# A change to a kernel

A Trainium2 kernel in raw Bass. Each change is traced through the code before it is run; then its result is given, and at the end why.

## The inputs

From the reference program:

~~~python
kernel_name = 'mk_gnn_preln_d2_gnn_r32_623a99'
~~~

The reference program's inputs, by name, type and shape:

~~~text
x: float32 [3125, 64]
src: int32 [103125]
dst: int32 [103125]
edge_attr_64: float32 [103125, 64]
edge_weight: float32 [103125]
L0_gnn_We1: float32 [192, 64]
L0_gnn_be1: float32 [64]
L0_gnn_We2: float32 [64, 64]
L0_gnn_be2: float32 [64]
L0_gnn_We3: float32 [64, 64]
L0_gnn_be3: float32 [64]
L0_gnn_Wn1: float32 [128, 64]
L0_gnn_bn1: float32 [64]
L0_gnn_Wn2: float32 [64, 64]
L0_gnn_bn2: float32 [64]
L0_gnn_Wn3: float32 [64, 64]
L0_gnn_bn3: float32 [64]
L1_gnn_var_u: float32 [64, 8]
L1_gnn_var_c: float32 [8]
L1_gnn_var_w: float32 [8, 64, 64]
L1_gnn_var_b: float32 [64]
~~~

## The kernel

This version passes the check below. Parts that the changes do not touch are left out, as marked.

~~~python
from contextlib import ExitStack
import concourse.bass as bass
from concourse import mybir
F32 = mybir.dt.float32
I32 = mybir.dt.int32
BF16 = mybir.dt.bfloat16
ALU = mybir.AluOpType
ACT = mybir.ActivationFunctionType
AX_X = mybir.AxisListType.X
N = 3125
E = 103125
D = 64
M = 8
P = 125
NB = N // P
NT = E // P
TG = 3
NG = NT // TG
GE = TG * P
PAIRS = NG // 2
TRASH = N
LANES = 128
ROWS = N + 2 * P
IC = 75
NIC = NT // IC
DC = D + 1
# ... lines 27 to 32 stand in the diff
WP = WG * PARTS
ROUND = 1.5 * 2.0 ** 23
CB = 4
NCH = -(-NB // CB)
CW = CB * P
OB = 7
NOC = -(-NB // OB)
# ... lines 40 to 43 left out
HW = HV + 2 * LL
def chunk_blocks(c):
    return range(c * CB, min(NB, c * CB + CB))
def chunk_cols(c):
    return c * CW, min(N, c * CW + CW)
def out_blocks(c):
    return c * OB, min(NB, c * OB + OB)
def build_gnn(nc, a, out):
# ... lines 52 to 54 left out
    tB3 = nc.dram_tensor("table_dst_parts", (N * PARTS, D), BF16, kind="Internal").ap()
    tU3 = nc.dram_tensor("table_logit_src_parts", (N * PARTS, M), BF16, kind="Internal").ap()
# ... lines 57 to 62 left out
    tK = nc.dram_tensor("keys", (E + LL,), I32, kind="Internal").ap()
    sum0 = [nc.dram_tensor(f"sum0_{q}", (ROWS, DC), F32, kind="Internal").ap() for q in range(TG)]
    sum1 = [nc.dram_tensor(f"sum1_{q}", (ROWS, D), F32, kind="Internal").ap() for q in range(TG)]
    with ExitStack() as ctx:
        def sb(name, shape, dt=F32):
            return ctx.enter_context(nc.sbuf_tensor(name, shape, dt))
        def sem(name):
            return ctx.enter_context(nc.semaphore(name))
        bank = [ctx.enter_context(nc.psum_tensor(f"bank{k}", [128, 512], F32)) for k in range(8)]
# ... lines 72 to 81 left out
        wn2 = sb("wn2", [DC, D])
        wn3 = sb("wn3", [DC, D])
        w_z = sb("w_z", [DC, M, D])
        w_u = sb("w_u", [DC, 2 * M])
        vb = sb("vb", [P, D])
# ... lines 87 to 92 stand in the diff
        src_i = sb("src_i", [P, NT + RB * TG], I32)
        dst_i = sb("dst_i", [P, NT + RB * TG], I32)
        src_f = sb("src_f", [P, NT])
        dst_f = sb("dst_f", [P, NT])
        wgt = sb("wgt", [P, NT])
# ... lines 98 to 101 left out
        first_of = sb("first_of", [1, NG], I32)
        span = sb("span", [P, 4])
        flag = sb("flag", [1, 8])
        flag_i = sb("flag_i", [1, 2], I32)
        deg = sb("deg", [P, 2, NB])
        deg_up = sb("deg_up", [P, 2, NB])
        upto = sb("upto", [P, 3])
        start_i = sb("start_i", [LANES, NB], I32)
        key_own = sb("key_own", [P, NT])
        HK = sb("HK", [P, RB, TG, LL], I32)
# ... lines 112 to 118 stand in the diff
        hT = sb("hT", [DC, N])
        sT = sb("sT", [DC, N])
        nT2 = sb("nT2", [DC, N])
        ab = sb("ab", [P, 2, NB, D])
        smf = sb("sm", [LANES, NB * HW])
        urow = sb("urow", [P, NB, M])
        tab_a, tab_b = ab[:, 0], ab[:, 1]
        abf = ab[:].rearrange("p h b f -> p (h b f)")
        sq = tab_a
        sT_of = sT[:].rearrange("c (p b) -> c b p", b=NB)
# ... lines 129 to 134 stand in the diff
        rows = smf[:].rearrange("p (b f) -> p b f", b=NB)
        lists = rows[:, :, HV:HW]
        hv = rows[0:P, :, 0:HV]
        X = sb("X", [128, RB, TG, 2 * D])
        XT = sb("XT", [128, RB, GE])
        H1 = sb("H1", [DC, RB, GE])
        H2 = sb("H2", [P, RB, TG, DC])
        KBT = sb("KBT", [WP, RB, GE], I32)
        OD = sb("OD", [WP, GE])
        one_col = sb("one_col", [WP, 1])
        OT = sb("OT", [WP, RB, GE], BF16)
        BW = sb("BW", [WP, RB, D], BF16)
        OE = sb("OE", [P, RB, TG, WG])
        slot_s = sb("slot_s", [LANES, RB, TG], I32)
        G = sb("G", [LANES, RB, TG, HW])
# ... lines 150 to 153 left out
        R = sb("R", [DC, M, RB, WG])
        L = sb("L", [P, RB, TG, M])
        EX = sb("EX", [P, RB, TG, M])
# ... lines 157 to 161 left out
        slot_d = sb("slot_d", [P, 2, TG], I32)
        slot_c = sb("slot_c", [P, 2, TG], I32)
        Gf = G[0:P].rearrange("p j q f -> p (j q f)")
        KB = Gf[:, 0:2 * GE].bitcast(I32).rearrange("p (j e) -> p j e", j=2)
        S = Gf[:, 2 * GE:4 * GE].rearrange("p (j q e) -> p j q e", j=2, q=TG)
        SL = Gf[:, 4 * GE:5 * GE].rearrange("p (q e) -> p q e", q=TG)
        C = Gf[:, 5 * GE:5 * GE + 2 * TG * DC].rearrange("p (j q f) -> p j q f", j=2, q=TG)
# ... lines 169 to 173 left out
        zero = Zf[:, 0:(NB + 1) * DC].rearrange("p (b f) -> p b f", f=DC)
        key_w = Zf[0:IC, 0:2 * NIC * P].rearrange("p (c e t) -> p c e t", e=P, t=2)
        key_raw = found[0:IC].rearrange("p n t -> p (n t)")[:, 0:NIC * P].rearrange("p (c e) -> p c e", e=P)
        b_parts = G[0:P].rearrange("p j q f -> p (j q f)").bitcast(BF16)[:, 0:NB * PARTS * D].rearrange(
            "p (b k f) -> p b k f", k=PARTS, f=D)
        u_parts = sb("u_parts", [P, NB, PARTS, M], BF16)
        u_rest = sb("u_rest", [P, NB, M])
        key_int = h[0:IC].rearrange("p b f -> p (b f)")[:, 0:NIC * P].bitcast(I32).rearrange("p (c e) -> p c e", e=P)
# ... lines 182 to 184 left out
        const_ready = sem("const_ready")
# ... lines 186 to 191 left out
        tA_out = sem("tA_out")
# ... lines 193 to 198 left out
        gat_a = [[sem(f"gather{l}_a{j}") for j in range((RB, 2)[l])] for l in range(2)]
# ... lines 200 to 205 left out
        sum1_dve = sem("sum1_dve")
        sT_ready = sem("sT_ready")
        flag_ready = sem("flag_ready")
        proof_ready = sem("proof_ready")
        win_dve = sem("win_dve")
# ... lines 211 to 216 stand in the diff
        lists_in = sem("lists_in")
        yT_zero = sem("yT_zero")
        u_out, v_out, hv_out = sem("u_out"), sem("v_out"), sem("hv_out")
        b_split, b_out, u_split = sem("b_split"), sem("b_out"), sem("u_split")
# ... lines 221 to 226 left out
        f_T, f_XT, f_OT, f_h1, f_H1, f_h2, f_H2, f_OE, f_seg, f_acc, f_same = (
# ... lines 228 to 291 left out
        def over_groups(eng, body, depth=DEPTH):
            for s in range(2 * RB):
                body(s // RB, s % RB)
            with eng.Fori(2, TURNS) as t:
                for j in range(RB):
                    body(t, j)
            for s in range(TURNS * RB, NG + depth):
                body(s // RB, s % RB)
        def back(step, t, j, k):
            jk = (j - k) % RB
            tk = t + (j - k - jk) // RB
            if not isinstance(t, int) or 0 <= RB * tk + jk < NG:
                step(tk, jk)
        def over_pairs(eng, body, depth):
            for s in range(2 * RB):
                body(s // RB, s % RB, s // RB % 2)
            with eng.Fori(1, TURNS // 2) as i:
                for u in range(2):
                    for j in range(RB):
                        body(2 * i + u, j, u)
            for s in range(TURNS * RB, NG + depth):
                body(s // RB, s % RB, s // RB % 2)
        def back_pair(step, t, j, k, u):
            jk = (j - k) % RB
# ... lines 316 to 321 stand in the diff
                eng.wait_ge(counter, g + 1)
        def turns_done(eng, counter, t, j):
            if not isinstance(t, int) or t > 0:
                eng.wait_ge(counter, t)
        def load_flag(eng):
            eng.wait_ge(flag_ready, 1)
            return eng.value_load(flag_i[0:1, 0:1], min_val=0, max_val=1)
        def load_proof(eng):
            eng.wait_ge(proof_ready, 1)
# ... lines 331 to 337 stand in the diff
        @block.sync
        def _(sp):
            sp.dma_start(x[:], a["x"].rearrange(nodes, p=P)).then_inc(x_in, 16)
            sp.dma_start(rawi[:, 0], a["src"].rearrange("(c q p) -> q c p", q=IC, p=P)).then_inc(idx_in, 16)
            sp.dma_start(rawi[:, 1], a["dst"].rearrange("(c q p) -> q c p", q=IC, p=P)).then_inc(idx_in, 16)
            sp.dma_start(raw[:, 2], a["edge_weight"].rearrange("(c q p) -> q c p", q=IC, p=P)).then_inc(idx_in, 16)
            We1 = a["L0_gnn_We1"]
            loads = [
# ... lines 346 to 348 left out
                (w_ab[D:DC, 0:D], a["L0_gnn_be1"].unsqueeze(0)),
                (w2[0:D, :], a["L0_gnn_We2"]), (w2[D:DC, :], a["L0_gnn_be2"].unsqueeze(0)),
                (w3[0:D, :], a["L0_gnn_We3"]), (w3[D:DC, :], a["L0_gnn_be3"].unsqueeze(0)),
                (wn1h[0:D, :], a["L0_gnn_Wn1"][0:D, :]), (wn1h[D:DC, :], a["L0_gnn_bn1"].unsqueeze(0)),
                (wn1a[:], a["L0_gnn_Wn1"][D:2 * D, :]),
                (wn2[0:D, :], a["L0_gnn_Wn2"]), (wn2[D:DC, :], a["L0_gnn_bn2"].unsqueeze(0)),
                (wn3[0:D, :], a["L0_gnn_Wn3"]), (wn3[D:DC, :], a["L0_gnn_bn3"].unsqueeze(0)),
                (w_z[0:D], a["L1_gnn_var_w"].rearrange("m c d -> c m d")),
                (w_u[0:D, M:2 * M], a["L1_gnn_var_u"]), (w_u[D:DC, M:2 * M], a["L1_gnn_var_c"].unsqueeze(0)),
                (vb[:], a["L1_gnn_var_b"].partition_broadcast(P)),
            ]
            sp.wait_ge(pool_memset, 1)
            for dst, src in loads:
                sp.dma_start(dst, src).then_inc(weights_in, 16)
            done_act(sp, TABLES[-1])
            sp.dma_start(tA.rearrange(nodes, p=P), tab_a).then_inc(tA_out, 16)
            flag_ = load_flag(sp)
            with sp.If(flag_):
                def edges0w(t, j):
                    g = RB * t + j
                    done(sp, f_T, t, j, RB)
                    sp.dma_start(X[0:P, j, :, 0:D], edge_in[bass.ds(g * GE, GE), :].rearrange("(q p) f -> p q f", p=P)
# ... lines 371 to 373 left out
                    sp.dma_start(KBT[:, j, :], a["dst"][bass.ds(g * GE, GE)].partition_broadcast(WP)
                                 ).then_inc(kbt_load[0][j], 16)
                def tables0w(t, j):
                    g = RB * t + j
                    done(sp, f_same, t, j, RB)
                    sp.sem_inc(sp_go, 1)
                    keys = tK[bass.ds(g * GE + 1, GE + LL - 1)]
                    sp.dma_start(HK[:, j], bass.AP(keys.tensor, keys.offset, [[1, P], [P, TG], [1, LL]])
                                 ).then_inc(hk_load[j], 16)
                    done(sp, f_h1, t, j, RB)
# ... lines 384 to 393 stand in the diff
                sp.dma_start(tB3.rearrange("(p b k) f -> p b (k f)", p=P, k=PARTS),
                             b_parts.rearrange("p b k f -> p b (k f)")).then_inc(b_out, 16)
                sp.wait_ge(b_out, 16)
                sp.wait_ge(next_out, 32)
                over_groups(sp, lambda t, j: back(rows0w, t, j, 0))
            with sp.Else():
# ... lines 400 to 403 left out
                def rows0(i, j):
# ... lines 405 to 407 left out
                    sp.dma_start(X[0:P, j, :, 0:D], edge_in[bass.ds(g * GE, GE), :].rearrange("(q p) f -> p q f", p=P)
                                 ).then_inc(rows_in[0][j], 16)
                    sp.dma_start(KB[:, j, :], a["dst"][bass.ds(g * GE, GE)].partition_broadcast(P)
# ... lines 411 to 421 left out
            sp.wait_ge(lists_in, 16 * NB)
            for half, chunks in HALVES:
                b0, b1 = blocks_in(chunks)
                done_dve(sp, ("u", half))
                sp.dma_start(tH.rearrange(nodes, p=P)[:, b0:b1, :], rows[0:P, b0:b1, :]).then_inc(hv_out, 16)
            sp.wait_ge(u_split, 2 * PARTS - 1)
            sp.dma_start(tU3.rearrange("(p b k) m -> p b (k m)", p=P, k=PARTS),
                         u_parts[:].rearrange("p b k m -> p b (k m)")).then_inc(u_out, 16)
            def rows1w(t, j):
# ... lines 431 to 433 left out
                sp.dma_start(KBT[:, j, :], a["dst"][bass.ds(g * GE, GE)].partition_broadcast(WP)
# ... lines 435 to 437 left out
                first = sp.value_load(first_of[0:1, bass.ds(g, 1)], min_val=0, max_val=N - WG)
                sp.dma_start(UW[:, j, :], tU3[bass.ds(first * PARTS, WP), :]).then_inc(uw_load[j], 16)
# ... lines 440 to 444 left out
            with sp.Else():
# ... lines 446 to 450 left out
                for b in range(NB):
                    sp.wait_ge(z_act, b + 1)
                    sp.dma_start(tZrow.rearrange(nodes, p=P)[:, b, :], zrow[:, b % 2, :]).then_inc(z_out[b % 2], 16)
                def rows1(i, j):
                    g = 2 * i + j
                    sp.wait_ge(dve_g[1], g * DVE1 + D1_S)
                    sp.dma_start(KB[:, j, :], a["src"][bass.ds(g * GE, GE)].partition_broadcast(P)
# ... lines 458 to 466 left out
            for c in range(NOC):
                b0, b1 = out_blocks(c)
                sp.wait_ge(y_ready, c + 1)
                sp.dma_start(out.rearrange(nodes, p=P)[:, b0:b1, :], h[:, b0:b1, :]).then_inc(y_out, 16)
            sp.wait_ge(y_out, 16 * NOC)
        @block.gpsimd
        def _(pool):
            pool.memset(w_ab[:], 0.0)
            pool.memset(w_u[:], 0.0).then_inc(pool_memset, 1)
            pool.memset(ident[:], 0.0).then_inc(const_ready, 1)
            pool.wait_ge(const_ready, 1)
            pool.affine_select(out=ident[:], in_=ident[:], compare_op=ALU.not_equal, fill=1.0, base=0,
                               pattern=[[-1, 128]], channel_multiplier=1).then_inc(const_ready, 1)
            pool.wait_ge(const_ready, 2)
            pool.memset(tri[:], 1.0).then_inc(const_ready, 1)
            pool.wait_ge(const_ready, 3)
            pool.affine_select(out=tri[:], in_=tri[:], compare_op=ALU.is_gt, fill=0.0, base=0,
                               pattern=[[-1, P]], channel_multiplier=1).then_inc(const_ready, 1)
            pool.iota(trash[:], [[0, 1]], base=TRASH, channel_multiplier=1,
                      allow_small_or_imprecise_dtypes=True).then_inc(const_ready, 1)
            pool.iota(part[:], [[0, 1]], base=0, channel_multiplier=1,
# ... lines 488 to 493 stand in the diff
                    (src_i[:, NT:], 0), (sT[:], 0.0), (nT2[D:DC, :], 1.0),
                    (w_z[D:DC], 0.0), (R[:], 0.0), (filler[:], 1.0))):
                pool.wait_ge(const_ready, CONSTS - 11 + n)
                pool.memset(what, value).then_inc(const_ready, 1)
# ... lines 498 to 504 stand in the diff
            def gathers1w(t, j):
                done(pool, slots_ready[1], t, j)
                pool.sem_inc(pool_go, 1)
                for q in range(TG):
                    pool.indirect_dma_start(G[:, j, q, :], None, tH,
                                            bass.IndirectOffsetOnAxis(ap=slot_s[:, j, q:q + 1], axis=0)
                                            ).then_inc(g_gather[j], 16)
            def gathers(l, i, j):
# ... lines 513 to 515 left out
                for q in range(TG):
                    to_a = X[0:P, j, q, D:2 * D] if l == 0 else U[:, j, q, :]
                    to_b = Y[:, j, q, :] if l == 0 else Z[:, j, q, :]
                    pool.indirect_dma_start(to_a, None, tA if l == 0 else tU,
                                            bass.IndirectOffsetOnAxis(ap=slot_s[0:P, j, q:q + 1], axis=0)
                                            ).then_inc(gat_a[l][j], 16)
                    pool.indirect_dma_start(to_b, None, tB if l == 0 else tZrow,
                                            bass.IndirectOffsetOnAxis(ap=slot_d[:, j, q:q + 1], axis=0)
                                            ).then_inc(gat_b[l][j], 16)
                    if l == 1:
                        pool.indirect_dma_start(V[:, j, q, :], None, tV,
                                                bass.IndirectOffsetOnAxis(ap=slot_d[:, j, q:q + 1], axis=0)
                                                ).then_inc(gat_b[1][j], 16)
            def scatters(l, i, j):
# ... lines 530 to 535 left out
                for q in range(TG):
                    pool.indirect_dma_start((sum0, sum1)[l][q],
                                            bass.IndirectOffsetOnAxis(ap=slot_c[:, j, q:q + 1], axis=0),
# ... lines 539 to 548 left out
            pool.wait_ge(tA_out, 16)
# ... lines 550 to 562 left out
            for b in range(NB):
                pool.indirect_dma_start(lists[:, b, :], None, tE1,
                                        bass.IndirectOffsetOnAxis(ap=start_i[:, b:b + 1], axis=0)
# ... lines 566 to 573 left out
            with pool.Else():
# ... lines 575 to 578 left out
                for k in range(2):
                    pool.wait_ge(z_out[k], 16 * len(range(k, NB, 2)))
                by_pairs(1)
        @block.scalar
        def _(act):
# ... lines 584 to 587 left out
            def slots(l, i, j):
                g = 2 * i + j
                act.copy(slot_s[0:P, j, :], src_i[:, bass.ds(g * TG, TG)])
                act.copy(slot_d[:, j, :], dst_i[:, bass.ds(g * TG, TG)]).then_inc((slots_ready[0], slots_g)[l], 1)
# ... lines 592 to 597 left out
            act.wait_ge(const_ready, CONSTS)
# ... lines 599 to 609 left out
            def group0(i, j):
                g = 2 * i + j
                act.wait_ge(pe_g[0], (g + 2) * PE0 + P0_T)
                act.copy(XT[:, j, :], bank[j % 2][:, 0:GE]).then_inc(act_g[0], 1)
                slots(0, i + 1, j)
                act.wait_ge(pe_g[0], (g + 2) * PE0 + P0_H1)
                act.activation(H1[0:D, j, :], bank[2 + j % 2][0:D, 0:GE], ACT.Relu).then_inc(act_g[0], 1)
# ... lines 617 to 619 left out
            act.wait_ge(const_ready, CONSTS)
# ... lines 621 to 623 left out
            def edge_keys():
                act.wait_ge(keys_ready, 1)
                act.copy(key_int, key_raw).then_inc(keys_split, 1)
                act.wait_ge(keys_split, 1)
                act.dma_start(tK[0:E].rearrange("(c q p) -> q c p", q=IC, p=P), key_int).then_inc(next_out, 16)
                act.dma_start(tK[E:].unsqueeze(0), no_key_i[:]).then_inc(next_out, 16)
                act.copy(key_w[:, :, :, 0], key_raw)
                act.copy(key_w[:, :, :, 1], raw[:, 2]).then_inc(keys_split, 1)
                act.wait_ge(keys_split, 2)
                act.dma_start(tE[0:2 * E].rearrange("(c q p t) -> q c p t", q=IC, p=P, t=2), key_w
                              ).then_inc(keys_out, 16)
                act.dma_start(tE[2 * E:].unsqueeze(0), no_key[:]).then_inc(keys_out, 16)
            def slots_w(l, t, j):
                act.copy(slot_s[0:P, j, :], src_i[:, bass.ds((RB * t + j) * TG, TG)]).then_inc(slots_ready[l], 1)
            def turned_w(t, j):
                done(act, f_T, t, j)
                done(act, f_h1, t, j, RB)
                act.copy(XT[:, j, :], bank[j % 2][:, 0:GE]).then_inc(f_XT, 1)
                slots_w(0, t + 1, j)
            def hidden1_w(t, j):
                done(act, f_h1, t, j)
                done(act, f_h2, t, j, RB)
                act.activation(H1[0:D, j, :], bank[2 + j % 2][0:D, 0:GE], ACT.Relu).then_inc(f_H1, 1)
# ... lines 647 to 675 left out
            def hidden(s, to, from_, c):
                lo, hi = chunk_cols(c)
                done_pe(act, (s, c))
                act.activation(to[0:D, lo:hi], bank[from_ + c % 2][0:D, 0:hi - lo], ACT.Relu).then_inc(act_step, 1)
# ... lines 680 to 696 left out
            def exps_w(t, j):
                done(act, u_L, t, j)
                for q in range(TG):
                    last = act.activation(EX[:, j, q], L[:, j, q], ACT.Exp, bias=most[:, j, q:q + 1], scale=1.0)
                last.then_inc(u_EX, 1)
# ... lines 702 to 743 left out
        def _(dve):
            def step(ins):
                ins.then_inc(dve_step, 1)
            windows = [0]
            def win(ins):
                windows[0] += 1
                ins.then_inc(win_dve, 1)
# ... lines 751 to 792 left out
            dve.wait_ge(const_ready, 7)
# ... lines 794 to 813 left out
            with dve.If(flag_):
                of_b = tab_b
                done_act(dve, TABLES[-1])
                for k in range(PARTS):
                    dve.tensor_copy(b_parts[:, :, k, :], of_b).then_inc(b_split, 1)
                    if k < PARTS - 1:
                        dve.wait_ge(b_split, k + 1)
                        win(dve.tensor_tensor(of_b, of_b, b_parts[:, :, k, :], ALU.subtract))
            with dve.Else():
                dve.sem_inc(win_dve, PARTS - 1)
            dve.wait_ge(const_ready, 2)
# ... lines 825 to 835 left out
            dve.wait_ge(const_ready, CONSTS)
            def equal_rows(l, i, j, keys):
                g = 2 * i + j
                base, s = (g + 2) * (DVE0, DVE1)[l], dve_g[l]
                kf = keys[:, bass.ds(g * TG, TG)]
                dve.wait_ge(rows_in[l][j], (i + 1) * (32, 16)[l])
                dve.wait_ge(pe_g[l], (g + 1) * (PE0, PE1)[l])
                dve.tensor_tensor(S[:, j], KB[:, j, :].rearrange("p (q f) -> p q f", q=TG),
                                  kf.unsqueeze(2).to_broadcast([P, TG, P]), ALU.is_equal).then_inc(s, 1)
                dve.wait_ge(s, base + D0_S)
                dve.tensor_tensor(SL[:], S[:, j], tri[:].unsqueeze(1).to_broadcast([P, TG, P]),
                                  ALU.mult).then_inc(s, 1)
                dve.wait_ge(s, base + D0_SL)
                dve.tensor_reduce(dd[:, 0], SL[:], AX_X, ALU.add).then_inc(s, 1)
                dve.wait_ge(s, base + D0_CNT)
                dve.tensor_scalar(dd[:, 1], dd[:, 0], 1.0, None, ALU.min).then_inc(s, 1)
                dve.tensor_scalar(dd[:, 2], kf, -1.0, trash[:, 0:1], ALU.mult, ALU.add).then_inc(s, 1)
                dve.wait_ge(s, base + D0_OFF)
                dve.tensor_tensor(dd[:, 3], dd[:, 1], dd[:, 2], ALU.mult).then_inc(s, 1)
                dve.wait_ge(s, base + D0_MUL)
                dve.wait_ge(retired[l], TG * g)
                dve.tensor_tensor(slot_c[:, j, :], dd[:, 3], kf, ALU.add).then_inc(s, 1)
            def group0(i, j):
                g = 2 * i + j
                base = (g + 2) * DVE0
                equal_rows(0, i, j, dst_f)
                dve.wait_ge(gat_a[0][j], (i + 1) * 16 * TG)
                dve.wait_ge(gat_b[0][j], (i + 1) * 16 * TG)
                dve.tensor_tensor(X[0:P, j, :, D:2 * D], X[0:P, j, :, D:2 * D], Y[:, j], ALU.add).then_inc(dve_g[0], 1)
# ... lines 865 to 867 left out
            def window_t(t, j):
                dve.wait_ge(kbt_load[0][j], (t + 1) * 16)
                done(dve, f_h1, t, j, RB)
                dve.tensor_scalar(OT[:, j, :], KBT[:, j, :], base_p[:, bass.ds(RB * t + j, 1)], None,
                                  ALU.is_equal).then_inc(f_OT, 1)
            def window_e(t, j):
                done(dve, f_seg, t, j, RB)
                dve.tensor_tensor(OE[:, j], iota_g[:].unsqueeze(1).to_broadcast([P, TG, WG]),
                                  rel_g[:, bass.ds((RB * t + j) * TG, TG)].unsqueeze(2).to_broadcast([P, TG, WG]),
                                  ALU.is_equal).then_inc(f_OE, 1)
            def add_window(t, j):
                done(dve, f_seg, t, j)
                done(dve, f_acc, t, j, 1)
                first = dve.value_load(first_of[0:1, bass.ds(RB * t + j, 1)], min_val=0, max_val=N - WG)
                to = sT[:, bass.ds(first, WG)]
                dve.tensor_tensor(to, to, bank[6 + j % 2][0:DC, 0:WG], ALU.add).then_inc(f_acc, 1)
            def same_next(t, j):
                dve.wait_ge(hk_load[j], (t + 1) * 16)
                for q in range(TG):
                    last = dve.tensor_scalar(same[:, j % 2, q, :], HK[:, j, q, :],
                                             key_own[:, bass.ds((RB * t + j) * TG + q, 1)], None, ALU.is_equal)
                last.then_inc(f_same, 1)
# ... lines 890 to 900 stand in the diff
                over_groups(dve, body0w)
                dve.wait_ge(f_acc, NG)
                dve.sem_inc(sT_ready, 1)
            with dve.Else():
                with dve.Fori(0, PAIRS) as i:
# ... lines 906 to 913 left out
            def on_deg(ins):
                degs[0] += 1
                ins.then_inc(deg_dve, 1)
                dve.wait_ge(deg_dve, degs[0])
            dve.wait_ge(deg_in, 16)
            on_deg(dve.tensor_reduce(proof[:, 2:3], deg[:, 0, :], AX_X, ALU.max))
            on_deg(dve.tensor_scalar(proof[:, 1:2], proof[:, 2:3], float(LL), None, ALU.is_gt))
            on_deg(dve.tensor_reduce(proof[:, 3:4], pairs[:], AX_X, ALU.add))
# ... lines 922 to 926 left out
            while k < NB:
                on_deg(dve.tensor_copy(deg_up[:, 1 - from_, NB - k:], deg_up[:, from_, NB - k:]))
                on_deg(dve.tensor_tensor(deg_up[:, 1 - from_, 0:NB - k], deg_up[:, from_, 0:NB - k],
# ... lines 930 to 932 left out
            on_deg(dve.tensor_reduce(upto[:, 0:2], bank[7][0:P, NB:3 * NB].rearrange("p (k b) -> p k b", k=2), AX_X,
                                     ALU.add))
            on_deg(dve.tensor_tensor(upto[:, 2:3], upto[:, 1:2], upto[:, 0:1], ALU.subtract))
# ... lines 936 to 938 left out
            logits_of = bank[6][0:P, 0:NB * 2 * M].rearrange("p (b m) -> p b m", m=2 * M)
            def copy_logits(half, b0, b1):
                done_pe(dve, ("u", half))
                step(dve.tensor_copy(hv[:, b0:b1, D:HV], logits_of[:, b0:b1, 0:M]))
                step(dve.tensor_copy(urow[:, b0:b1, :], logits_of[:, b0:b1, M:2 * M]))
            for half, chunks in HALVES:
                b0, b1 = blocks_in(chunks)
# ... lines 946 to 953 left out
                layer_norm(half, b0, b1, hv[:, b0:b1, 0:D])
            copy_logits('"', b0, b1)
            def group1(i, j):
                g = 2 * i + j
                base, s = (g + 2) * DVE1, dve_g[1]
                equal_rows(1, i, j, src_f)
                dve.wait_ge(gat_a[1][j], (i + 1) * 16 * TG)
                dve.wait_ge(gat_b[1][j], (i + 1) * 32 * TG)
                dve.tensor_tensor(L[:, j], U[:, j], V[:, j], ALU.add).then_inc(s, 1)
                dve.wait_ge(s, base + D1_LOG)
                dve.tensor_reduce(r4[:, 0], L[:, j], AX_X, ALU.max).then_inc(s, 1)
                dve.wait_ge(s, base + D1_MAX)
                dve.tensor_tensor(L[:, j], L[:, j], r4[:, 0].unsqueeze(2).to_broadcast([P, TG, M]),
                                  ALU.subtract).then_inc(s, 1)
                dve.wait_ge(act_g[1], (g + 2) * ACT1 + A1_EXP)
                dve.tensor_reduce(r4[:, 1], EX[:, j], AX_X, ALU.add).then_inc(s, 1)
                dve.wait_ge(s, base + D1_SUM)
                dve.reciprocal(r4[:, 2], r4[:, 1]).then_inc(s, 1)
                dve.wait_ge(s, base + D1_REC)
                dve.tensor_tensor(r4[:, 3], r4[:, 2], wgt[:, bass.ds(g * TG, TG)], ALU.mult).then_inc(s, 1)
                dve.wait_ge(s, base + D1_QS)
                dve.tensor_tensor(EX[:, j], EX[:, j], r4[:, 3].unsqueeze(2).to_broadcast([P, TG, M]),
                                  ALU.mult).then_inc(s, 1)
                dve.wait_ge(s, base + D1_QW)
                for q in range(TG):
                    zq = Z[:, j, q, 0:M * D].rearrange("p (m f) -> p m f", m=M)
                    last = dve.tensor_tensor(zq, zq, EX[:, j, q].unsqueeze(2).to_broadcast([P, M, D]), ALU.mult)
                last.then_inc(s, 1)
# ... lines 982 to 984 left out
            def split_u(ins, n):
                ins.then_inc(u_split, 1)
# ... lines 987 to 997 left out
            def reverse_edges(t, j):
                dve.wait_ge(g_gather[j], (t + 1) * 16 * TG)
                dve.tensor_tensor(EQW[:, :, 0, :], g_list[:, j, :, :, 0],
                                  edge_cols(key_back, t, j).unsqueeze(2).to_broadcast([P, TG, LL]),
                                  ALU.is_equal).then_inc(u_EQ, 1)
# ... lines 1003 to 1013 left out
            def logits_max(t, j):
                done(dve, u_log, t, j)
                dve.tensor_reduce(most[:, j], L[:, j], AX_X, ALU.max, negate=True).then_inc(u_L, 1)
            def exp_sums(t, j):
                done(dve, u_EX, t, j)
                dve.tensor_reduce(r4[:, 1], EX[:, j], AX_X, ALU.add).then_inc(u_sum, 1)
# ... lines 1020 to 1029 left out
            def window_places(t, j):
                dve.tensor_tensor(OE[:, j], iota_g[:].unsqueeze(1).to_broadcast([P, TG, WG]),
                                  edge_cols(rel_g, t, j).unsqueeze(2).to_broadcast([P, TG, WG]),
                                  ALU.is_equal).then_inc(u_OH, 1)
            def window_weights(t, j):
# ... lines 1035 to 1037 left out
                dve.tensor_tensor(Q[:, j % 2], OE[:, j].unsqueeze(2).to_broadcast([P, TG, M, WG]),
                                  EX[:, j].unsqueeze(3).to_broadcast([P, TG, M, WG]), ALU.mult).then_inc(u_Q, 1)
# ... lines 1040 to 1042 left out
            def add_outputs(t, j, u):
                dve.wait_ge(u_y, t + 1)
                done(dve, u_acc, t, j, 1)
                to = yT[:, bass.ds(place["at"], WG)]
                dve.tensor_tensor(to, to, bank[6 + u][0:D, j * WG:(j + 1) * WG], ALU.add).then_inc(u_acc, 1)
            proofs = [0]
            def on_proof(ins):
                proofs[0] += 1
                ins.then_inc(proof_dve, 1)
# ... lines 1052 to 1081 left out
            with dve.If(proof_):
                for c in range(NOC):
                    b0, b1 = out_blocks(c)
                    dve.wait_ge(y_pe, c + 1)
                    dve.tensor_tensor(h[:, b0:b1, :], x[:, b0:b1, :], bank[1 + c][0:P, 0:(b1 - b0) * D].rearrange(
# ... lines 1087 to 1101 left out
        def _(pe):
            def turn_nodes(name, chunks, of):
                for c in chunks:
                    if c >= 2:
                        done_act(pe, (name, c - 2))
                    for n, b in enumerate(chunk_blocks(c)):
                        last = pe.transpose(bank[c % 2][0:D, n * P:(n + 1) * P], of[:, b, 0:D], ident[0:P, 0:P])
                    last.then_inc(pe_step, 1)
            pe.wait_ge(const_ready, 2)
            done_dve(pe, "rawf")
            for k in range(6):
                what, half = k // 2, k % 2
                for n, c in enumerate(range(0, 6) if half == 0 else range(6, NIC)):
                    last = pe.transpose(bank[2 + k][0:P, n * IC:(n + 1) * IC], raw[:, what, c, :], ident[0:IC, 0:IC])
                last.then_inc(pe_step, 1)
# ... lines 1117 to 1121 left out
            pe.wait_ge(const_ready, CONSTS)
            pe.wait_ge(weights_in, 16 * WL)
            done_act(pe, ("hT", NCH - 1))
            for c in range(NCH):
# ... lines 1126 to 1130 left out
                for n, b in enumerate(chunk_blocks(c)):
                    last = pe.matmul(bank[c % 2][0:P, n * 2 * D:(n + 1) * 2 * D], hT[:, b * P:(b + 1) * P], w_ab[:],
                                     start=True, stop=True)
                last.then_inc(pe_step, 1)
# ... lines 1135 to 1141 left out
            def group0(i, j):
# ... lines 1143 to 1145 left out
                for q in range(TG):
                    last = pe.transpose(bank[j % 2][:, q * P:(q + 1) * P], X[0:P, j, q, :], ident[0:P, 0:P])
                last.then_inc(pe_g[0], 1)
                pe.wait_ge(act_g[0], (g + 2) * ACT0 + A0_XT)
                pe.matmul(bank[2 + j % 2][0:D, 0:GE], w_ex[:], XT[:, j, :], start=True, stop=True).then_inc(pe_g[0], 1)
                pe.wait_ge(act_g[0], (g + 2) * ACT0 + A0_H1)
                for q in range(TG):
                    last = pe.matmul(bank[4 + j % 2][0:P, q * D:(q + 1) * D], H1[:, j, q * P:(q + 1) * P], w2[:],
                                     start=True, stop=True)
                last.then_inc(pe_g[0], 1)
                pe.wait_ge(act_g[0], (g + 2) * ACT0 + A0_H2)
                for q in range(TG):
                    last = pe.matmul(bank[6 + j % 2][0:P, q * DC:(q + 1) * DC], S[:, j, q, :], H2[:, j, q, :],
# ... lines 1159 to 1176 stand in the diff
                pe.matmul(bank[2 + j % 2][0:D, 0:GE], w_ex[:], XT[:, j, :], start=True, stop=False)
                pe.matmul(bank[2 + j % 2][0:D, 0:GE], BW[:, j, :], OT[:, j, :], start=False, stop=True
                          ).then_inc(f_h1, 1)
            def layer2_w(t, j):
                done(pe, f_H2, t, j, 2)
                fill(bank[4 + j % 2])
                done(pe, f_H1, t, j)
                for q in range(TG):
                    last = pe.matmul(bank[4 + j % 2][0:P, q * D:(q + 1) * D], H1[:, j, q * P:(q + 1) * P], w2[:],
                                     start=True, stop=True)
                last.then_inc(f_h2, 1)
            def segment_w(t, j):
                done(pe, f_acc, t, j, 2)
                fill(bank[6 + j % 2])
                done(pe, f_H2, t, j)
                done(pe, f_OE, t, j)
                for q in range(TG):
# ... lines 1194 to 1204 stand in the diff
            with pe.Else():
                with pe.Fori(0, PAIRS) as i:
                    group0(i, 0)
                    group0(i, 1)
                group0(PAIRS, 0)
                pe.wait_ge(sum_dve, 2)
                for c in range(NCH):
                    if c >= 2:
                        pe.wait_ge(sum_act, c - 1)
                    for n, b in enumerate(chunk_blocks(c)):
                        last = pe.transpose(bank[c % 2][0:DC, n * P:(n + 1) * P], sm[0:P, 0, b, :], ident[0:P, 0:P])
                    last.then_inc(sum_pe, 1)
            def degree_sums():
                pe.wait_ge(deg_in, 16)
                pe.matmul(bank[7][0:P, NB:2 * NB], tri[:], deg[:, 0, :], start=True, stop=True)
                pe.matmul(bank[7][0:P, 2 * NB:3 * NB], ones[:], deg[:, 0, :], start=True, stop=True
                          ).then_inc(deg_pe, 1)
            pe.wait_ge(sT_ready, 1)
            for k in range(NCH + 2):
# ... lines 1224 to 1240 left out
                if k >= 2:
# ... lines 1242 to 1245 left out
                    for n, b in enumerate(chunk_blocks(c)):
                        last = pe.matmul(bank[4 + c % 2][0:P, n * D:(n + 1) * D], nT2[:, b * P:(b + 1) * P], wn3[:],
                                         start=True, stop=True)
                    last.then_inc(pe_step, 1)
            for half, chunks in HALVES:
# ... lines 1251 to 1253 left out
                for b in range(*blocks_in(chunks)):
                    last = pe.matmul(bank[6][0:P, b * 2 * M:(b + 1) * 2 * M], hT[:, b * P:(b + 1) * P], w_u[:],
                                     start=True, stop=True)
                last.then_inc(pe_step, 1)
            def group1(i, j):
                g = 2 * i + j
                pe.wait_ge(dve_g[1], (g + 2) * DVE1 + D1_Z)
                for q in range(TG):
                    for m in range(M):
                        last = pe.matmul(bank[6 + j % 2][0:P, q * D:(q + 1) * D], S[:, j, q, :],
                                         Z[:, j, q, m * D:(m + 1) * D], start=(m == 0), stop=(m == M - 1))
                last.then_inc(pe_g[1], 1)
            def logits_w(t, j):
# ... lines 1267 to 1269 left out
                for q in range(TG):
                    last = pe.matmul(bank[4 + j % 2][0:P, q * M:(q + 1) * M], OT[:, j, q * P:(q + 1) * P],
                                     UW[:, j, :], start=True, stop=True)
                last.then_inc(u_U, 1)
            def aggregate_w(t, j):
                done(pe, u_Q, t, j)
                done(pe, u_R, t, j, 2)
                for q in range(TG):
                    last = pe.matmul(bank[2 + j % 2][0:D, 0:WM], G[0:P, j, q, 0:D],
                                     Q[:, j % 2, q].rearrange("p m n -> p (m n)"), start=(q == 0), stop=(q == TG - 1))
                last.then_inc(u_agg, 1)
            def outputs_w(t, j, u):
# ... lines 1282 to 1286 left out
                for m in range(M):
                    last = pe.matmul(bank[6 + u][0:D, 0:RB * WG], w_z[:, m, :], R[:, m].rearrange("c j n -> c (j n)"),
                                     start=(m == 0), stop=(m == M - 1))
                last.then_inc(u_y, 1)
# ... lines 1291 to 1298 left out
            with pe.If(proof_):
                for c in range(NOC):
                    b0, b1 = out_blocks(c)
                    for b in range(b0, b1):
                        last = pe.transpose(bank[1 + c][0:P, (b - b0) * D:(b - b0 + 1) * D], yT_of[:, b, :],
                                            ident[0:D, 0:D])
                    last.then_inc(y_pe, 1)
# ... lines 1306 to 1333 left out
~~~

## The check

Each version is built for the chip and then run in the instruction-level simulator with its race detector on. The run must end, and the outputs must be finite and agree with the reference within bounds. A version can fail by a data race, a semaphore race, a deadlock, NaN or inf, wrong values, a read of memory that it has not written, or a refusal by the build. The simulator fills memory that was never written with NaN and refuses most reads of bytes that still belong to an earlier tile.

## Change 1, to the kernel above

~~~diff
--- before.py
+++ after.py
@@ -27,6 +27,10 @@
 ZC = M * D
 RB = 4
 TURNS = NG // RB
+PICK_J = 2
+PICK_Q = 2
+PICK_COL = 320
+PICK_HALF = 13
 WG = 16
 WM = WG * M
 PARTS = 3
@@ -87,6 +91,8 @@
         eps_col = sb("eps_col", [P, 1])
         iota_g = sb("iota_g", [P, WG])
         part = sb("part", [WP, 1])
+        node_id = sb("node_id", [P, NB])
+        senders = sb("senders", [P, P], I32)
         node_of = sb("node_of", [WP, 1])
         no_key = sb("no_key", [1, 2 * LL])
         no_key_i = sb("no_key_i", [1, LL], I32)
@@ -112,7 +118,7 @@
         same = sb("same", [P, 2, TG, LL], BF16)
         pairs = sb("pairs", [P, NT])
         proof = sb("proof", [P, 4])
-        filler = sb("filler", [128, 384], BF16)
+        filler = sb("filler", [128, PICK_COL], BF16)
         x = sb("x", [P, NB, D])
         h = sb("h", [P, NB, D])
         st = sb("st", [P, 4, NB])
@@ -129,6 +135,8 @@
         yT = sT[0:D, :]
         yT_of = yT.rearrange("c (p b) -> c b p", b=NB)
         sm = smf[:, 0:TG * NB * DC].rearrange("p (q b f) -> p q b f", q=TG, b=NB)
+        pick_in = smf[0:P, 0:2400].bitcast(BF16).rearrange("p (b k f) -> p b k f", k=PARTS, f=D)
+        pick = smf[0:P, 2400:2400 + NB * P // 2 + 1].bitcast(BF16)[:, 0:NB * P].rearrange("p (b e) -> p b e", e=P)
         raw = smf[0:IC, 0:3 * NIC * P].rearrange("p (k c e) -> p k c e", k=3, e=P)
         rawi = abf[0:IC, 0:2 * NIC * P].bitcast(I32).rearrange(
             "p (k c e) -> p k c e", k=2, e=P)
@@ -211,6 +219,8 @@
         win_pe = sem("win_pe")
         keys_ready, keys_split = sem("keys_ready"), sem("keys_split")
         keys_out, next_out = sem("keys_out"), sem("next_out")
+        a_split, senders_in = sem("a_split"), sem("senders_in")
+        f_pick, f_picked, f_rows = sem("f_pick"), sem("f_picked"), sem("f_rows")
         hk_load = [sem(f"hk_load{j}") for j in range(RB)]
         deg_in = sem("deg_in")
         deg_pe, deg_dve, start_ready = sem("deg_pe"), sem("deg_dve"), sem("start_ready")
@@ -316,6 +326,8 @@
             dt = (j - k - jk) // RB
             if not isinstance(t, int) or 0 <= RB * (t + dt) + jk < NG:
                 step(t + dt, jk, (u + dt) % 2)
+        def picked(t, j):
+            return j == PICK_J and (not isinstance(t, int) or t >= 2)
         def done(eng, counter, t, j, k=0):
             g = RB * t + j - k
             if not isinstance(t, int) or g >= 0:
@@ -331,7 +343,7 @@
             return eng.value_load(flag_i[0:1, 1:2], min_val=0, max_val=1)
         edge_in = a["edge_attr_64"]
         nodes = "(p b) f -> p b f"
-        CONSTS = 18
+        CONSTS = 19
         WIN_SPAN = []
         WL = 19
         block = ctx.enter_context(nc.Block())
@@ -384,10 +396,17 @@
                     sp.sem_inc(sp_go, 1)
                     first = sp.value_load(first_of[0:1, bass.ds(g, 1)], min_val=0, max_val=N - WG)
                     sp.dma_start(BW[:, j, :], tB3[bass.ds(first * PARTS, WP), :]).then_inc(bw_load[j], 16)
+                def senders0w(t):
+                    if not isinstance(t, int) or t >= 3:
+                        sp.wait_ge(f_pick, t - 2)
+                    first = (RB * t + PICK_J) * GE + PICK_Q * P
+                    sp.dma_start(senders[:], a["src"][bass.ds(first, P)].partition_broadcast(P)).then_inc(senders_in, 16)
                 def rows0w(t, j):
                     if not (isinstance(t, int) and t == 0):
                         edges0w(t, j)
                     tables0w(t, j)
+                    if j == RB - 1 and not (isinstance(t, int) and not 1 <= t < TURNS):
+                        senders0w(t + 1)
                 for j in range(RB):
                     edges0w(0, j)
                 sp.wait_ge(b_split, PARTS)
@@ -488,6 +507,8 @@
                       allow_small_or_imprecise_dtypes=True).then_inc(const_ready, 1)
             pool.iota(iota_g[:], [[1, WG]], base=0, channel_multiplier=0,
                       allow_small_or_imprecise_dtypes=True).then_inc(const_ready, 1)
+            pool.iota(node_id[:], [[1, NB]], base=0, channel_multiplier=NB,
+                      allow_small_or_imprecise_dtypes=True).then_inc(const_ready, 1)
             for n, (what, value) in enumerate((
                     (slot_s[:], 0), (start_i[:], 0),
                     (hT[D:DC, :], 1.0), (H1[D:DC, :, :], 1.0), (H2[:, :, :, D:DC], 1.0),
@@ -498,7 +519,7 @@
             def gathers0w(t, j):
                 done(pool, slots_ready[0], t, j)
                 pool.sem_inc(pool_go, 1)
-                for q in range(TG):
+                for q in range(PICK_Q if picked(t, j) else TG):
                     pool.indirect_dma_start(X[:, j, q, D:2 * D], None, tA,
                                             bass.IndirectOffsetOnAxis(ap=slot_s[:, j, q:q + 1], axis=0)
                                             ).then_inc(gat_a[0][j], 16)
@@ -890,11 +911,48 @@
             def count_same(t, j):
                 done(dve, f_same, t, j)
                 dve.tensor_reduce(pairs[:, bass.ds((RB * t + j) * TG, TG)], same[:, j % 2], AX_X, ALU.add)
+            def split_a(ins):
+                ins.then_inc(a_split, 1)
+            def parts_of_a(t, j):
+                if isinstance(t, int) and t == 0 and j == 0:
+                    dve.wait_ge(tA_out, 16)
+                    dve.wait_ge(keys_split, 2)
+                    split_a(dve.tensor_copy(pick_in[:, :, 0, :], tab_a))
+                if isinstance(t, int) and t == 0 and j == 1:
+                    dve.wait_ge(a_split, 1)
+                    split_a(dve.tensor_tensor(tab_a, tab_a, pick_in[:, :, 0, :], ALU.subtract))
+                if isinstance(t, int) and t == 0 and j == 2:
+                    dve.wait_ge(a_split, 2)
+                    split_a(dve.tensor_copy(pick_in[:, :, 1, :], tab_a))
+                if isinstance(t, int) and t == 0 and j == 3:
+                    dve.wait_ge(a_split, 3)
+                    split_a(dve.tensor_tensor(tab_a, tab_a, pick_in[:, :, 1, :], ALU.subtract))
+                if isinstance(t, int) and t == 1 and j == 0:
+                    dve.wait_ge(a_split, 4)
+                    split_a(dve.tensor_copy(pick_in[:, :, 2, :], tab_a))
+            def pick_places(t, b0, b1):
+                dve.wait_ge(senders_in, (t - 1) * 16)
+                ins = dve.tensor_tensor(pick[:, b0:b1, :], senders[:].unsqueeze(1).to_broadcast([P, b1 - b0, P]),
+                                        node_id[:, b0:b1].unsqueeze(2).to_broadcast([P, b1 - b0, P]), ALU.is_equal)
+                if b1 == NB:
+                    ins.then_inc(f_pick, 1)
+            def picked_rows(t):
+                dve.wait_ge(f_picked, t - 1)
+                dve.tensor_reduce(X[0:P, PICK_J, PICK_Q, D:2 * D], bank[7][0:P, PICK_COL:PICK_COL + PARTS * D].rearrange(
+                    "p (k f) -> p f k", k=PARTS), AX_X, ALU.add).then_inc(f_rows, 1)
             def body0w(t, j):
                 back(window_t, t, j, 0)
                 back(same_next, t, j, 2)
                 back(window_e, t, j, 2)
                 back(count_same, t, j, 2)
+                parts_of_a(t, j)
+                if j == 1 and picked(t, PICK_J) and not (isinstance(t, int) and t > TURNS):
+                    picked_rows(t)
+                if not (isinstance(t, int) and not 1 <= t < TURNS):
+                    if j == 2:
+                        pick_places(t + 1, 0, PICK_HALF)
+                    if j == 3:
+                        pick_places(t + 1, PICK_HALF, NB)
                 back(add_window, t, j, 3)
             flag_ = load_flag(dve)
             with dve.If(flag_):
@@ -1159,18 +1217,20 @@
                                      start=True, stop=True)
                 last.then_inc(pe_g[0], 1)
             def fill(to):
-                pe.matmul(to[:, 0:384], filler[:, 0:128], filler[:], start=True, stop=True)
+                pe.matmul(to[:, 0:PICK_COL], filler[:, 0:128], filler[:], start=True, stop=True)
             def turn_w(t, j):
                 done(pe, f_XT, t, j, 2)
-                fill(bank[j % 2])
                 pe.wait_ge(x_load[j], (t + 1) * 16)
-                pe.wait_ge(gat_a[0][j], (t + 1) * 16 * TG)
+                if picked(t, j):
+                    pe.wait_ge(gat_a[0][j], 2 * 16 * TG + (t - 1) * 16 * PICK_Q)
+                    pe.wait_ge(f_rows, t - 1)
+                else:
+                    pe.wait_ge(gat_a[0][j], (t + 1) * 16 * TG)
                 for q in range(TG):
                     last = pe.transpose(bank[j % 2][:, q * P:(q + 1) * P], X[0:P, j, q, :], ident[0:P, 0:P])
                 last.then_inc(f_T, 1)
             def layer1_w(t, j):
                 done(pe, f_H1, t, j, 2)
-                fill(bank[2 + j % 2])
                 done(pe, f_OT, t, j)
                 pe.wait_ge(bw_load[j], (t + 1) * 16)
                 done(pe, f_XT, t, j)
@@ -1194,11 +1254,20 @@
                     last = pe.matmul(bank[6 + j % 2][0:DC, 0:WG], H2[:, j, q, :], OE[:, j, q, :],
                                      start=(q == 0), stop=(q == TG - 1))
                 last.then_inc(f_seg, 1)
+            def pick_rows(t):
+                pe.wait_ge(a_split, 2 * PARTS - 1)
+                pe.wait_ge(f_pick, t - 1)
+                for b in range(NB):
+                    last = pe.matmul(bank[7][0:P, PICK_COL:PICK_COL + PARTS * D], pick[:, b, :],
+                                     pick_in[:, b].rearrange("p k f -> p (k f)"), start=(b == 0), stop=(b == NB - 1))
+                last.then_inc(f_picked, 1)
             def body0w(t, j):
                 back(turn_w, t, j, 0)
                 back(layer1_w, t, j, 1)
                 back(layer2_w, t, j, 2)
                 back(segment_w, t, j, 3)
+                if j == 0 and picked(t, PICK_J) and not (isinstance(t, int) and t > TURNS):
+                    pick_rows(t)
             flag_ = load_flag(pe)
             with pe.If(flag_):
                 over_groups(pe, body0w)
~~~

### Trace

1. The diff in order.
- Constants `PICK_J=2`, `PICK_Q=2`, `PICK_COL=320`, `PICK_HALF=13`.
- SBUF: `node_id` [125,25], `senders` [125,125] I32; `filler` goes from 384 to 320 columns. Views `pick_in` and `pick` lie in `smf`.
- Semaphores `a_split`, `senders_in`, `f_pick`, `f_picked`, `f_rows`.
- Helper `picked`; `CONSTS` 18 to 19; one iota.
- SP: `senders0w`. Pool: two gathers instead of three for picked groups.
- DVE: `parts_of_a`, `pick_places`, `picked_rows`. PE: `pick_rows` into bank 7, columns 320:512; new waits in `turn_w`; two `fill` calls removed.

2. Constants. NT=825, NG=275, TURNS=68. Groups run from (0,0) to (68,2). `picked` holds for t=2..68 at j=2, 67 times; group 274 is (68,2), so the tail is included.

3. `const_ready`. Before the loop the count was 7 and is now 8. The loop waits `CONSTS - 11 + n` = 8+n, so it starts at 8 and, with 11 memsets, ends at 19. The printed `dve.wait_ge(const_ready, 7)` still covers `iota_g`, because the new iota follows it.

4. Views in `smf`. `pick_in` needs 25\*3\*64 = 4800 bf16 = 2400 words. `pick` needs 3125 bf16, which fits in 1563 words: 2400..3963. `sm` alone spans 4875 words, so both fit. The old content is `raw`, words 0..4125. Its last printed reader is `act.copy(key_w[:, :, :, 1], raw[:, 2])`, which raises `keys_split` to 2; DVE waits for 2 before writing. The raw transposes on PE precede the index data that the flag uses. `tab_a` is overwritten by the subtractions; its DMA to tA is closed by `dve.wait_ge(tA_out, 16)`. The later `lists` gathers need start positions that DVE computes after this loop. Nothing is read unwritten: all 25 blocks of `pick` are filled by 0:13 and 13:25.

5. Split count. (0,0) to (0,3) and (1,0) give five increments; PE waits `2 * PARTS - 1` = 5. Each dependent DVE step waits on 1, 2, 3, 4. The three bf16 parts rebuild about 24 bits, so precision is adequate.

6. Selection arithmetic. `node_id[p,b]` = 25p+b, matching the `(p b) f` layout of `tab_a`. `pick[:, b, :]` is [125,125] stationary and the moving operand is [125,192]; the output [125,192] is exactly columns 320..511. The reduction over k is right. `first` for t=68 is 274\*375+250 = 103000, ending at 103125 = E.

7. `senders`. SP issues for turn 2 at (1,3), for turn 68 at (67,3). Turn t waits `f_pick` >= t-2, meaning the previous use finished. DVE waits (t-1)\*16: 16 for t=2, 1072 for t=68; one DMA is in flight, so no partial counts mix.

8. Can this hang? DVE at (t-1,2) waits for an SP DMA issued at (t-1,3). SP there needs `f_same` through group (t-2,3), which DVE finishes at (t-1,1), and `f_h1` through (t-2,3), which PE finishes at (t-1,0). Both lie earlier. PE's `pick_rows(t)` at (t,0) needs `f_pick` = t-1 from DVE (t-1,3). DVE `picked_rows(t)` at (t,1) needs PE (t,0). PE `turn_w(t,2)` needs DVE (t,1). There is no cycle, and the tail t=68 does the last of each; t=69 is excluded by `t > TURNS`.

9. Gather counts for `gat_a[0][2]`. Turns 0 and 1 give 96. For t=2 the wait is 96+32=128; for t=68 it is 96+67\*32. Each is the full total. The slot `X[0:P,2,2,D:2D]` is written by DVE after `f_picked`. That comes from PE after its transposes of turn t-1, and matmuls complete in program order, so the old read is closed.

10. Reuse of `pick`. DVE writes the next selection at (t,2), after waiting on `f_picked` at (t,1). The 25 matmuls have ended.

11. Removed fills. Transposes still write banks 0/1 over columns 0:375 on all 128 output partitions, and layer 1 opens its group with start=True. The waits `f_XT` and `f_H1` stay. The remaining `fill` writes 320 columns and stops before the picked columns.

12. Bank 7. Its users in this loop are `segment_w` for odd j, `fill`, the new `pick_rows`, and DVE reads by `add_window` for odd j and by `picked_rows`. Accumulation groups on PE are not interleaved, so `has_written` clearing costs nothing.
Are PE writes kept apart from DVE reads? For `picked_rows(t)`, the next bank 7 write is `segment_w(t-1,3)` at PE (t,2), after `turn_w(t,2)` has waited `f_rows`. That pair is ordered.
Now PE (t,0), with t=2: `back(segment_w, t, j, 3)` runs group (1,1), odd, bank 7, and raises `f_seg`. Immediately afterwards `pick_rows(2)` waits `a_split` >= 5 and `f_pick` >= 1, both produced by DVE by step (1,3), then issues 25 matmuls onto bank 7 partitions 0:125.
DVE at (2,0) runs `add_window(1,1)`, released by that same `f_seg`, reading `bank[6 + j % 2][0:DC, 0:WG]`: bank 7, partitions 0:65. Its completion is `f_acc`. The only `f_acc` wait on PE is `done(pe, f_acc, t, j, 2)` in `segment_w`, which for group (1,1) covers group (0,3), not (1,1).

13. Does another line order the pair? `f_pick` for turn 2 comes from DVE (1,3), before that read. `f_H2`, `f_OE` and the gathers all precede it too. Nothing orders them. The bytes are disjoint (columns 0:16 against 320:512), but the Trainium skill's PSUM page says a TensorE write and a VectorE read in one bank and quadrant collide even on disjoint columns. Quadrants 0 to 2 are shared. The same pair recurs for t=2..68, and both sides are released by about the same event.

14. Remaining places. The operands are legal: DVE takes one PSUM input in `picked_rows`, and `senders` against `node_id` has two SBUF inputs from partition 0. SBUF growth is about half a KiB. The total semaphore count rests on lines left out.

15. Weighing. Data values, counts and progress all hold. The one fault is bank 7: `pick_rows(t)` writes while `add_window` of group (t-1,1) may read, with no wait on its `f_acc`. Detection depends on the check treating a bank as the unit; a byte-only view would let the version through. The forecast is a PSUM bank conflict, first at turn 2, with a pass as the serious alternative.

Verdict before the run: it fails with a data race (chance of passing: 47 in 100).

### Result

The version failed with a data race.

~~~text
PsumBankConflict: PSUM bank conflict (core 0): DVE READ(bank7) and the earlier PE WRITE(bank7) both use PSUM bank 7, partitions 0-31, and nothing orders them: the earlier instruction is PE instruction #206 and engine DVE is only synchronized with PE instructions through #182.
Prior Instruction I-5364 :  PE Matmult out=[dt.float32@bank7_set+320:[[512, 125], [1, 192]]] in=[dt.bfloat16@sm_set+4416:[[10000, 125], [1, 192]], dt.bfloat16@sm_set+7675:[[10000, 125], [1, 125]]] start_tensor_calc=False stop_tensor_calc=False tile_size=(128, 128) tile_position=(0, 0) 
Current Instruction I-3179 : DVE TensorTensor out=[dt.float32@sT_set:R[DVE_tmp_3182][[3125, 65], [1, 16]]] in=[dt.float32@sT_set:R[DVE_tmp_3182][[3125, 65], [1, 16]], dt.float32@bank7_set:[[512, 65], [1, 16]]] op=AluOpType.add  update:S[f_acc]++1
~~~

## Trying a fix

Steps 12 and 13 found this: PE #206 is a matmul of `pick_rows`, I-3179 the read in `add_window`; DVE is synchronized only through #182. PE must wait for that group's `f_acc` before writing bank 7; placed in `pick_rows`, one wait covers every turn.

~~~diff
--- before.py
+++ after.py
@@ -1258,4 +1258,5 @@
                 pe.wait_ge(a_split, 2 * PARTS - 1)
                 pe.wait_ge(f_pick, t - 1)
+                done(pe, f_acc, t, 0, RB - 1)
                 for b in range(NB):
                     last = pe.matmul(bank[7][0:P, PICK_COL:PICK_COL + PARTS * D], pick[:, b, :],
~~~

The wait counts 4t-2 window additions, so group (t-1,1) has been read before PE writes bank 7. DVE reaches that addition with `f_seg`, which PE raises just before `pick_rows`, and needs no later PE work, so no cycle appears. `f_acc` increments are chained on DVE, and `f_rows` guards the next bank 7 write. The remaining risk is a second fault hidden behind the first, or in left-out lines; a pass is likely. Chance of passing: 85 in 100.

The patched version passed the check.

The run confirms that the one added wait, for `f_acc` at 4t-2, removes the conflict and that the build, values and progress hold; the patched version was not run on a chip. It cures the fault: the read of group (t-1,1) ends before PE writes the picks. It gives up the overlap of the pick matmuls with that `add_window`, and keeps the rest of the change.

## Why change 1 failed

The deciding rule is on the PSUM page of the Trainium skill: a TensorE write and a VectorE read must be kept apart by bank and 32-partition quadrant, not by address.

Before the change, the loop's PE writes to bank 7 came from `segment_w` and its `fill`, behind `done(pe, f_acc, t, j, 2)`, which waits for the read of the bank's previous group.

A chip could be harmed (not run): the page reports `PSUM_COLLISION` and wrong data in colliding reads, if the two overlap in time.

The trace in hindsight. Steps 12 and 13 decided it: they name the pair of accesses and show how far PE's `f_acc` wait reaches.

The message settles the doubt in step 15 about "a byte-only view": disjoint columns were still reported. Step 4 ("last printed reader") and the semaphore total in step 14 rested on left-out lines. Step 15's "first at turn 2" fits the message, which prints no turn. No second fault was named, and the pass of the patched version shows none.

To carry over. When new matmuls borrow spare columns of a PSUM bank that another engine also accesses in the same 32-partition quadrant, check that semaphores order the two engines' accesses, directly or through other waits, because disjoint columns do not separate accesses in one bank and quadrant.
